# A change to a kernel

A Trainium2 kernel in raw Bass. Each change is traced through the code before it is run; then its result is given, and at the end why.

## The inputs

From the reference program:

~~~python
kernel_name = 'mk_perceiver_d1_seqx_r4_58ed81'
~~~

The reference program's inputs, by name, type and shape:

~~~text
x: float32 [16, 64, 256]
ctx_1024: float32 [16, 1601, 256]
L0_xattn_Wq: float32 [256, 1024]
L0_xattn_Wk: float32 [256, 1024]
L0_xattn_Wv: float32 [256, 1024]
L0_xattn_Wk_ip: float32 [256, 1024]
L0_xattn_Wv_ip: float32 [256, 1024]
L0_xattn_Wk_ap: float32 [256, 1024]
L0_xattn_Wv_ap: float32 [256, 1024]
L0_xattn_Wo: float32 [1024, 256]
L0_xattn_bo: float32 [256]
L0_xattn_rel_k: float32 [33, 64]
L0_xattn_rel_v: float32 [33, 64]
L0_xattn_alpha: float32 []
L0_xattn_beta: float32 []
L0_attn_w_attn: float32 [256, 768]
L0_attn_b_attn: float32 [768]
L0_attn_w_proj: float32 [256, 256]
L0_attn_b_proj: float32 [256]
L0_ffn_gate_w: float32 [8, 256]
L0_ffn_w1: float32 [8, 256, 256]
L0_ffn_b1: float32 [8, 256]
L0_ffn_w2: float32 [8, 256, 256]
L0_ffn_b2: float32 [8, 256]
L0_ffn_w3: float32 [8, 256, 256]
L0_ffn_b3: float32 [8, 256]
L0_ffn_sw1: float32 [512, 256]
L0_ffn_sw2: float32 [512, 256]
L0_ffn_sw3: float32 [256, 512]
~~~

## The kernel

This version passes the check below. Parts that the changes do not touch are left out, as marked.

~~~python
from contextlib import ExitStack
import math
import numpy as np
import concourse.bass as bass
from concourse import mybir
from concourse.alu_op_type import AluOpType as ALU
F32 = mybir.dt.float32
F16 = mybir.dt.float16
ACT = mybir.ActivationFunctionType
X = mybir.AxisListType.X
P = 128
B, NQ, D = 16, 64, 256
T = B * NQ
TT = T // P
KD = D // P
H, HD = 16, 64
INNER = H * HD
PAIRS = H // 2
TXT, IMG, CTX = 77, 16, 1601
TI = TXT + IMG
# ... lines 21 to 31 left out
SA, SW, SP = 16.0, 256.0, 4096.0
EPS = 1e-5
def mm3(pe, out, lhs, rhs, first=True, last=True):
    (lh, ll), (rh, rl) = lhs, rhs
    pe.matmul(out, lh, rh, start=first, stop=False)
    pe.matmul(out, lh, rl, start=False, stop=False)
    return pe.matmul(out, ll, rh, start=False, stop=last)
def split_hi(act, hi, src, scale):
    return act.activation(hi, src, ACT.Copy, scale=scale)
# ... lines 41 to 43 left out
    act.activation(src, src, ACT.Copy, scale=scale).then_inc(scaled[0], 1)
    act.wait_ge(*scaled)
    return act.activation(hi, src, ACT.Copy)
class Mem:
# ... lines 48 to 53 left out
    def sem(self, name):
        handle = self.ctx.enter_context(self.nc.semaphore(name))
        self.sems.append(handle)
        return handle
def make_identity(pool, ident, made):
    pool.memset(ident, 0.0).then_inc(made, 1)
    pool.wait_ge(made, 1)
    pool.affine_select(out=ident, in_=ident, compare_op=ALU.not_equal, fill=1.0, base=0,
                       pattern=[[-1, ident.shape[1]]], channel_multiplier=1).then_inc(made, 1)
class Norm:
# ... lines 64 to 72 left out
    def pool(self, pool):
        pool.memset(self.power[:, :], -0.5).then_inc(self.rstd_ready, 1)
        pool.wait_ge(self.moments_ready, TT)
        pool.tensor_scalar(self.rstd[:, :], self.mean_var[:, :, 1], EPS, None, ALU.add).then_inc(self.rstd_ready, 1)
# ... lines 77 to 84 left out
    def normalize(self, dve, xn, x):
        dve.wait_ge(self.rstd_ready, 3)
        for t in range(TT):
            dve.tensor_scalar(xn[:, t, :], x[:, t, :], self.mean_var[:, t, 0:1], self.rstd[:, t:t + 1],
# ... lines 89 to 96 left out
class AudioContext:
# ... lines 98 to 101 left out
    def load(self, sp, at, tail_at):
        sp.dma_start(self.nat[:, 0:NCH - 1, :], self.ctx[bass.ds(at, (NCH - 1) * P * D)].rearrange("(p c d) -> p c d", p=P, d=D)).then_inc(self.loaded, 16)
# ... lines 104 to 148 left out
def project(nc, m, a, scr, x, ident, audio, rel, queries, context, front):
    qT = front.qT
    xn = m.sb("xn_a", [P, TT, D])
    xnT = [m.sb(f"xnT_a{s}", [P, KD, T], F16) for s in "hl"]
# ... lines 153 to 169 left out
    bank = m.ps("bank_a", [P, 8, 512])
# ... lines 171 to 201 left out
    def _(sp):
        sp.dma_start(x[:, :, :], a["x"].rearrange("(t b) q d -> (b q) t d", b=2)).then_inc(x_loaded, 16)
        for n, name in enumerate(loads):
# ... lines 205 to 210 left out
            if n == 1:
# ... lines 212 to 214 left out
                for c, ab in enumerate(("alpha", "beta")):
# ... lines 216 to 226 left out
        HALF = PAIRS // 2
        for half in range(2):
# ... lines 229 to 232 left out
            sp.wait_ge(job_hi, K + (half + 1) * HALF * NK)
            sp.wait_ge(job_lo, K + (half + 1) * HALF * NK)
            for s in range(2):
                dst = scr["kt"].rearrange("b p (s m j) -> p b s m j", s=2, m=PAIRS)[:, :, s, half * HALF:(half + 1) * HALF, :]
                sp.dma_start(dst, KT[:, :, s, half * HALF:(half + 1) * HALF, :]).then_inc(kt_stored, 16)
        row = 0
        for c, (_, _, _, n) in enumerate(v_chunks):
# ... lines 240 to 258 left out
    def _(pool):
        make_identity(pool, ident[:, :], ident_made)
# ... lines 261 to 298 left out
        src = bank[:, (CT + g) % 8, 0:4 * TI].rearrange("p (k b j) -> p k b j", k=KD, b=2)
        return src[:, :, :, 0:TXT], src[:, :, :, TXT:TI]
    @block.tensor
    def _(pe):
        pe.wait_ge(ident_made, 2)
        for g in range(TT // 2):
            pe.wait_ge(norm.xn_ready, 2 * g + 2)
            for k in range(KD):
                for t in range(2):
                    at = (2 * k + t) * P
                    mm = pe.transpose(bank[:, XN + g, at:at + P], xn[:, 2 * g + t, k * P:(k + 1) * P], ident[:, :])
            mm.then_inc(job_ready, 1)
        pe.wait_ge(ctx_loaded, 32)
        for g in range(B // 2):
            if CT + g >= 8:
                pe.wait_ge(job_lo, CT + g - 7)
            for k in range(KD):
                for b in range(2):
                    at = (2 * k + b) * TI
                    mm = pe.transpose(bank[:, (CT + g) % 8, at:at + TI], ctx_ti[:, 2 * g + b, k * P:(k + 1) * P],
                                      ident[0:TI, 0:TI])
# ... lines 320 to 322 left out
        for i in range(0, PAIRS // 4):
            for u in range(4):
                for n in range(2):
                    job = Q + 2 * u + n
                    pe.wait_ge(job_lo, i * 8 + (job - 7))
                    for k in range(KD):
                        lhs = [w[:, k, bass.ds(i * (4 * P) + u * P, P)] for w in W["Wq"]]
                        rhs = [x_[:, k, n * 512:(n + 1) * 512] for x_ in xnT]
                        mm = mm3(pe, bank[:, job % 8, :], lhs, rhs, k == 0, k == KD - 1)
# ... lines 332 to 334 left out
        for i in range(0, PAIRS):
            for n in range(NK):
                pe.wait_ge(job_lo, i * NK + (K + n - NK + 1))
                name, src = ("Wk", txtT) if n < NK - 1 else ("Wk_ip", imgT)
                for k in range(KD):
                    lhs = [w[:, k, bass.ds(i * P, P)] for w in W[name]]
                    rhs = [(s[:, k, n * G:(n + 1) * G, :] if n < NK - 1 else s[:, k, :, :]).rearrange("p b j -> p (b j)") for s in src]
                    mm = mm3(pe, bank[:, (n + 4) % 8, 0:rhs[0].shape[1]], lhs, rhs, k == 0, k == KD - 1)
                mm.then_inc(job_ready, 1)
        pe.wait_ge(k_loaded, 32)
        pe.transpose(bank[:, REL_BANK, 0:NREL], k_rows[:, :, :].rearrange("r e d -> r (e d)"), ident[0:NREL, 0:NREL]).then_inc(k_turned, 1)
        pe.wait_ge(w_lo, 5)
        pe.wait_ge(w_hi, 5)
        for c, (name, src, at, rows) in enumerate(v_chunks):
            for n in range(2):
                job = V + 2 * c + n
                pe.wait_ge(job_lo, job - 4)
                for k in range(KD):
                    lhs = [s[:, k, :, :].rearrange("p b j -> p (b j)")[:, at:at + rows] for s in src]
                    rhs = [w[:, k, n * 512:(n + 1) * 512] for w in W[name]]
                    mm = mm3(pe, bank[0:rows, (4 + (job - V) % 5) % 8, :], lhs, rhs, k == 0, k == KD - 1)
                mm.then_inc(job_ready, 1)
            g = c - NPREP
            if g in range(PAIRS // 2):
# ... lines 359 to 362 left out
                for u in range(2):
                    for k in range(KD):
                        mm = pe.transpose(bank[:, 1 + g % 2, (2 * u + k) * P:(2 * u + k + 1) * P],
                                          staged[1][:, k, (2 * g + u) * P:(2 * g + u + 1) * P], ident[:, :])
# ... lines 367 to 369 left out
        for p in range(PAIRS):
            if p >= len(FOLD_BANKS):
                pe.wait_ge(front.fold_lo, p + 1 - len(FOLD_BANKS))
            for k in range(KD):
                mm = mm3(pe, bank[:, FOLD_BANKS[p % 3], k * P:(k + 1) * P], [w[:, p, k * P:(k + 1) * P] for w in audio.wkT],
# ... lines 375 to 377 left out
    def _(act):
# ... lines 379 to 413 left out
        for c, (_, _, _, rows) in enumerate(v_chunks):
# ... lines 415 to 424 left out
            if c < NPREP:
                for ps, cs in ctx_chunks(c):
                    ins = split_hi(act, front.ctx_s[0][ps, cs, :], context.nat[ps, cs, :], SA)
                ins.then_inc(front.csplit_hi, 1)
# ... lines 429 to 442 left out
    def _(dve):
# ... lines 444 to 450 left out
        norm.normalize(dve, xn, x)
# ... lines 452 to 455 left out
        for g in range(B // 2):
            dve.wait_ge(job_hi, CT + g + 1)
            for k in range(KD):
                for part, (src, dst) in enumerate(zip(ctx_job(g), (txtT, imgT))):
                    io = [s[:, k, 2 * g:2 * g + 2, :] for s in dst]
                    ins = split_lo(dve, io[1], src[:, k, :, :], io[0], SA)
            ins.then_inc(job_lo, 1)
# ... lines 463 to 478 left out
        for c, (_, _, _, rows) in enumerate(v_chunks):
# ... lines 480 to 486 left out
            if c < NPREP:
                dve.wait_ge(front.csplit_hi, c + 1)
                for ps, cs in ctx_chunks(c):
                    ins = split_lo(dve, front.ctx_s[1][ps, cs, :], context.nat[ps, cs, :], front.ctx_s[0][ps, cs, :], SA)
                ins.then_inc(front.csplit_lo, 1)
# ... lines 492 to 507 left out
        dve.tensor_scalar(gains[:, 0:1], gains[:, 0:1], 1.0, None, ALU.add)
        dve.tensor_scalar(gains[:, 1:2], gains[:, 1:2], 1.0, 1 / SA, ALU.add, ALU.mult)
def cross_attention(nc, m, a, scr, OT, audio, rel, queries, context, front, late, ident):
# ... lines 511 to 536 left out
    S = m.ps("S", [P, SB, 512])
# ... lines 538 to 561 left out
    ta_ready, tc_ready, td_ready = m.sem("text_scores_ready"), m.sem("tprob_turned"), m.sem("text_values_ready")
# ... lines 563 to 591 left out
    def _(sp):
# ... lines 593 to 595 left out
        def load_kt(at):
            sp.dma_start(KTb[:, :, :, :].rearrange("p s m j -> p (s m j)"),
                         flat(scr["kt"], at, P * KT_ROW).rearrange("(p f) -> p f", p=P)).then_inc(kt_loaded, 16)
# ... lines 599 to 651 left out
        def body(b, parity, left):
# ... lines 653 to 658 left out
            for p in range(PAIRS):
# ... lines 660 to 677 left out
                if p == 2 and left:
                    sp.wait_ge(ta_ready, 2 * b + 2)
# ... lines 680 to 692 left out
    def _(pool):
# ... lines 694 to 700 left out
        def prob_lo(r):
# ... lines 702 to 704 left out
            for n, c in enumerate(HALVES):
# ... lines 706 to 719 left out
        def add_relative(b, half):
# ... lines 721 to 723 left out
            pool.tensor_tensor(text, text, Rq[half][:, :, :], ALU.add).then_inc(r_added, 1)
# ... lines 725 to 753 left out
    def _(pe):
        def scores(r, p, parity, n):
            for k in range(KD):
                lhs = [q[:, k, p, :] for q in qf]
                if n < SB - 1:
                    rhs = [c[:, 4 * n:4 * n + 4, k, :] for c in ctxT[parity]]
                    mm = mm3(pe, S[:, n, :], lhs, rhs, k == 0, k == KD - 1)
                else:
                    full = [c[:, 4 * n:NCH - 1, k, :] for c in ctxT[parity]]
                    part = [c[:, NCH - 1, k, 0:TAIL] for c in ctxT[parity]]
                    mm3(pe, S[:, n, 0:3 * P], lhs, full, k == 0, False)
                    mm = mm3(pe, S[:, n, 3 * P:3 * P + TAIL], lhs, part, False, k == KD - 1)
            mm.then_inc(scores_ready, 1)
        def prob_ctx(r, parity, j):
            if j == 0:
                pe.wait_ge(pt_loaded[r % 2], 32 * (r // 2 + 1))
            for c in range(4 * j, 4 * j + 4):
                n = rows_of(c)
                mm = mm3(pe, Ub[:, 0:D], [t[0:n, c, :] for t in PT[r % 2]], [x[0:n, c, :] for x in ctx_s[parity]],
# ... lines 773 to 775 left out
        def turn_u(r):
            pe.wait_ge(u_normed, r + 1)
            for k in range(KD):
                mm = pe.transpose(M0[:, k * P:(k + 1) * P], u_sb[:, k * P:(k + 1) * P], ident[:, :])
            mm.then_inc(ut_ready, 1)
        def project_u(r, p):
            pe.wait_ge(ut_lo, r + 1)
            for k in range(KD):
                mm = mm3(pe, M0[:, 0:P], [w[:, k, p * P:(p + 1) * P] for w in wv], [u[:, k, :] for u in UT],
                         k == 0, k == KD - 1)
            mm.then_inc(proj_ready, 1)
        def fold(p, parity, bank=M0):
            for k in range(KD):
                mm = mm3(pe, bank[:, k * P:(k + 1) * P], [w[:, p, k * P:(k + 1) * P] for w in wkT],
                         [q[:, p, :] for q in BD[parity]])
            mm.then_inc(fold_ready, 1)
        def text_scores(b, half, parity):
# ... lines 793 to 798 left out
            for q in range(4):
                lhs = [BD[parity][s][:, 4 * half + q, :] for s in range(2)]
                mm3(pe, M1[:, q * P:q * P + TI], lhs, [KTb[:, s, 4 * half + q, :] for s in range(2)])
                mm = mm3(pe, M1[:, q * P + TI:q * P + KV], lhs, [t[:, :] for t in rel.kT])
            mm.then_inc(ta_ready, 1)
        def turn_text(b, half):
# ... lines 805 to 810 left out
            for q in range(4):
                mm = pe.transpose(M1[0:KV, q * P:(q + 1) * P], tprob[half][:, :, q], ident[:, :])
            mm.then_inc(tc_ready, 1)
        def text_values(b, half):
# ... lines 815 to 821 left out
            for q in range(4):
                at = (4 * half + q) * P
                mm = mm3(pe, M2[:, q * P:(q + 1) * P], [Vb[:, s, at:at + P] for s in range(2)],
# ... lines 825 to 877 left out
    def _(act):
# ... lines 879 to 893 left out
        def ctx_hi(j, parity):
            for ps, cs in chunks(j):
                ins = split_hi(act, ctx_s[parity][0][ps, cs, :], nat[ps, cs, :], SA)
            ins.then_inc(csplit_hi, 1)
        def fold_hi_(count, p, bank=M0):
# ... lines 899 to 904 left out
        def body(b, parity, left):
            for p in range(PAIRS):
# ... lines 907 to 913 left out
                if p in SCORES_AT:
                    half = SCORES_AT.index(p)
                    act.wait_ge(ta_ready, 2 * b + half + 1)
# ... lines 917 to 934 left out
                if p in QUERIES_AT and left > 1:
                    half = QUERIES_AT.index(p)
                    act.wait_ge(ta_ready, 2 * b + 2)
# ... lines 938 to 947 left out
    def _(dve):
        def row_max(r, n):
            dve.wait_ge(scores_ready, r * 3 + (n + 1))
            dve.tensor_reduce(maxes[:, n:n + 1], S[:, n, 0:width(n)], X, ALU.max).then_inc(maxes_ready, 1)
            if n == SB - 1:
# ... lines 953 to 955 left out
                dve.tensor_scalar(negmax[:, :], top[:, :], -1 / (SA * SA), math.log(SP), ALU.mult, ALU.add).then_inc(negmax_ready, 1)
# ... lines 957 to 965 left out
        def add_heads(b, pairs, src, scale):
            for e in range(2):
                h = slice(e * HD, (e + 1) * HD)
                dst = OT[h, pairs, bass.ds(b * NQ, NQ)]
                ins = dve.scalar_tensor_tensor(out=dst, in0=src[h, :, h], scalar=scale, in1=dst, op0=ALU.mult, op1=ALU.add)
            return ins
# ... lines 972 to 976 left out
        def fold_lo_(count, p, bank=M0):
            dve.wait_ge(fold_hi, count)
            split_lo(dve, qf[1][:, :, p, :], by_k(bank), qf[0][:, :, p, :], SA / (SA * SW)).then_inc(fold_lo, 1)
        def ctx_lo(count, j, parity):
            hi, lo = ctx_s[parity]
            dve.wait_ge(csplit_hi, count)
            for ps, cs in chunks(j):
                ins = split_lo(dve, lo[ps, cs, :], nat[ps, cs, :], hi[ps, cs, :], SA)
            ins.then_inc(csplit_lo, 1)
# ... lines 986 to 989 left out
        def text_sums(b, half):
            n = 2 * b + half + 1
            dve.wait_ge(te_ready, n)
            dve.tensor_reduce(tsum[:, 0, :], tprob[half][:, 0:TXT, :].rearrange("p x m -> p m x"), X, ALU.add)
            dve.tensor_reduce(tsum[:, 1, :], tprob[half][:, TXT:TI, :].rearrange("p x m -> p m x"), X, ALU.add).then_inc(tsum_ready, 1)
# ... lines 995 to 998 left out
        def text_ends(b, half):
            dve.wait_ge(far_ready, 2 * b + half + 1)
            ends = tprob[half][:, TI:KV:NREL - 1, :]
            dve.tensor_reduce(ends, far_prob[:, :, :, :].rearrange("p c x m -> p c m x"), X, ALU.add).then_inc(ends_ready, 1)
# ... lines 1003 to 1051 left out
class OutputWeights:
# ... lines 1053 to 1059 left out
    def piece(self, i):
        if i < 4:
            at = slice(2 * i, 2 * i + 2)
            return self.wo_f[:, at, :], [w[:, at, :] for w in self.wo]
        at = slice((i - 4) * D, (i - 3) * D)
        return self.w_f[:, :, at], [w[:, :, at] for w in self.w]
# ... lines 1066 to 1069 left out
    def pool(self, pool, x):
        pool.tensor_tensor(x[:, :, :], x[:, :, :], self.bo.unsqueeze(1).broadcast_to([P, TT, D]), ALU.add).then_inc(self.xb_ready, 1)
# ... lines 1072 to 1074 left out
        src, dst = self.piece(i)
        split_hi(act, dst[0], src, SW).then_inc(self.hi, 1)
    def vector(self, dve, i):
        src, dst = self.piece(i)
        dve.wait_ge(self.hi, i + 1)
        split_lo(dve, dst[1], src, dst[0], SW).then_inc(self.lo, 1)
def cross_output(nc, m, OT, x, weights, norm):
    O = [m.sb(f"O_{s}", [P, PAIRS, T], F16) for s in "hl"]
    bank = m.ps("out_bank", [P, TT, 512])
# ... lines 1084 to 1086 left out
    EIGHTH = T // 8
# ... lines 1088 to 1097 left out
    def _(dve):
# ... lines 1099 to 1103 left out
        for t in range(TT):
            dve.wait_ge(y_ready, t + 1)
            dve.scalar_tensor_tensor(out=x[:, t, :], in0=bank[:, t, 0:D], scalar=1 / (SA * SW), in1=x[:, t, :],
                                     op0=ALU.mult, op1=ALU.add).then_inc(x_ready, 1)
# ... lines 1108 to 1111 left out
    def _(pe):
        for t in range(TT):
            pe.wait_ge(o_lo, t + 1)
            for k in range(PAIRS):
                mm = mm3(pe, bank[:, t, 0:D], [o[:, k, t * P:(t + 1) * P] for o in O], [w[:, k, :] for w in weights.wo],
                         k == 0, k == PAIRS - 1)
            mm.then_inc(y_ready, 1)
class TurnedTokens:
    def __init__(self, m, name, bank):
        self.T = [m.sb(f"{name}_T{s}", [P, KD, T], F16) for s in "hl"]
        self.bank = bank
        self.ready, self.hi, self.lo = m.sem(name + "_turned"), m.sem(name + "_T_hi"), m.sem(name + "_T_lo")
    def tensor(self, pe, xn, xn_ready, ident):
        for g in range(TT // 2):
            pe.wait_ge(xn_ready, 2 * g + 2)
            for k in range(KD):
                for t in range(2):
                    at = (2 * k + t) * P
                    mm = pe.transpose(self.bank[:, g, at:at + P], xn[:, 2 * g + t, k * P:(k + 1) * P], ident[:, :])
            mm.then_inc(self.ready, 1)
    def io(self, g, s):
        return self.T[s][:, :, g * 2 * P:(g + 1) * 2 * P], self.bank[:, g, :].rearrange("p (k t) -> p k t", k=KD)
# ... lines 1134 to 1142 left out
def self_attention(nc, m, a, x, weights, norm, next_norm, next_weights, ident, used):
# ... lines 1144 to 1153 left out
    xn = m.sb("xn_b", [P, TT, D])
    qk = m.sb("qk_T", [P, 2 * NG, T])
# ... lines 1156 to 1163 left out
    oT = [m.sb(f"self_oT_{s}", [P, KD, T], F16) for s in "hl"]
    swapped = [m.sb(f"xn_b_swapped_{s}", [P, KD, T], F16) for s in "hl"]
    bank = m.ps("self_bank", [P, 8, 512])
# ... lines 1167 to 1195 left out
        for sem in used:
            sp.sem_clear(sem)
    @block.gpsimd
    def _(pool):
# ... lines 1200 to 1210 left out
        for u in range(TT * NG):
# ... lines 1212 to 1218 left out
            if u == 0:
                pool.wait_ge(norm.xn_ready, TT)
                pool.wait_ge(bp_loaded, 16)
                pool.tensor_tensor(x[:, :, :], x[:, :, :], b_p[:, :].unsqueeze(1).broadcast_to([P, TT, D]), ALU.add).then_inc(xb_ready, 1)
        next_norm.pool(pool)
    @block.tensor
    def _(pe):
        turned.tensor(pe, xn, norm.xn_ready, ident)
        pe.wait_ge(b_loaded, 16)
        pe.transpose(bank[:, 4, 0:4], b_rows[:, :], ident[0:4, 0:4]).then_inc(bias_turned, 1)
        pe.wait_ge(turned.lo, TT // 2)
        for job in range(NQK):
# ... lines 1231 to 1235 left out
            for k in range(KD):
                mm = mm3(pe, bank[:, 4 + job % 3, :], [x_[:, k, c * P:(c + 1) * P] for x_ in w],
                         [x_[:, k, n * 512:(n + 1) * 512] for x_ in turned.T], k == 0, k == KD - 1)
            mm.then_inc(qk_ready, 1)
        for job in range(2 * TT):
# ... lines 1241 to 1245 left out
            for k in range(KD):
                lhs = [x_[:, k, t * P:(t + 1) * P] for x_ in (swapped if other else turned.T)]
                mm = mm3(pe, bank[:, job % 2, 0:D], lhs, [x_[:, k, 2 * D:3 * D] for x_ in w], k == 0, k == KD - 1)
# ... lines 1249 to 1259 left out
        def values(u):
# ... lines 1261 to 1264 left out
            for c in range(4):
                mm = pe.transpose(bank[:, T_BANK[u % 2], c * P:(c + 1) * P],
                                  pr[u % AHEAD][:, 2 * c:2 * c + 2, :].rearrange("p h k -> p (h k)"), ident[:, :])
# ... lines 1268 to 1290 left out
        for t in range(TT):
# ... lines 1292 to 1294 left out
            for k in range(KD):
                mm = pe.transpose(bank[:, S_BANK[t % 2], k * P:(k + 1) * P], o_sb[:, t, k * P:(k + 1) * P], ident[:, :])
            mm.then_inc(oT_ready, 1)
        for t in range(TT):
# ... lines 1299 to 1302 left out
            for k in range(KD):
                mm = mm3(pe, bank[:, 6 + t % 2, 0:D], [o[:, k, t * P:(t + 1) * P] for o in oT],
# ... lines 1305 to 1339 left out
    def _(dve):
        norm.normalize(dve, xn, x)
        turned.vector(dve)
        dve.wait_ge(turned.lo, TT // 2)
        for src, dst in zip(turned.T, swapped):
# ... lines 1345 to 1349 left out
        for job in range(2 * TT):
            t, other = divmod(job, 2)
            dve.wait_ge(v_ready, job + 1)
            for e in range(2):
# ... lines 1354 to 1356 left out
                ins = dve.scalar_tensor_tensor(out=vd[h, 2 * t + (e ^ other), :, e, :], in0=src, scalar=1 / (SA * SW), in1=bias,
                                               op0=ALU.mult, op1=ALU.add)
            ins.then_inc(v_out, 1)
# ... lines 1360 to 1369 left out
        def add_up(u):
            t, g = divmod(u, NG)
            dve.wait_ge(exp_ready, u + 1)
            dve.tensor_reduce(total[:, t, g * G:(g + 1) * G], pr[u % AHEAD][:, :, :], X, ALU.add).then_inc(sum_ready, 1)
# ... lines 1374 to 1394 left out
        for t in range(TT):
            dve.wait_ge(y_ready, t + 1)
            dve.scalar_tensor_tensor(out=x[:, t, :], in0=bank[:, 6 + t % 2, 0:D], scalar=1 / (SA * SW), in1=x[:, t, :],
                                     op0=ALU.mult, op1=ALU.add).then_inc(y_added, 1)
# ... lines 1399 to 1401 left out
class ExpertWeights:
    E, HID = 8, 256
# ... lines 1404 to 1410 left out
        self.gate_loaded, self.bias_loaded, self.shared_loaded = m.sem("gate_loaded"), m.sem("bias_loaded"), m.sem("shared_loaded")
        self.expert_loaded = [m.sem(f"expert_loaded{i}") for i in range(2)]
    def load_shared(self, sp, a):
        sp.dma_start(self.shared[:, 0, :].rearrange("p (j d) -> p j d", d=D), a["sw1"].rearrange("(j p) d -> p j d", p=P)).then_inc(self.shared_loaded, 16)
        sp.dma_start(self.shared[:, 1, :].rearrange("p (j d) -> p j d", d=D), a["sw2"].rearrange("(j p) d -> p j d", p=P)).then_inc(self.shared_loaded, 16)
        sp.dma_start(self.shared[:, 2, :].rearrange("p (k i) -> p k i", k=KD), a["sw3"].rearrange("(k p) i -> p k i", p=P)).then_inc(self.shared_loaded, 16)
        sp.dma_start(self.gate_rows[:, :], a["gate_w"]).then_inc(self.gate_loaded, 16)
        for n, b in enumerate(("b1", "b2", "b3")):
            rows = slice(n * self.E * KD, (n + 1) * self.E * KD)
            sp.dma_start(self.bias_rows[rows, :], a[b].rearrange("e (k p) -> (e k) p", p=P)).then_inc(self.bias_loaded, 16)
    def load_expert(self, sp, a, e):
        for n, w in enumerate(self.NAMES):
            sp.dma_start(self.expert[e % 2][:, n, :, :], a[w][e].rearrange("(k p) d -> p k d", p=P)).then_inc(self.expert_loaded[e % 2], 16)
def experts(nc, m, a, scr, x, weights, norm, out, ident):
    E, HID, SHID = 8, 256, 512
    KH, KS = HID // P, SHID // P
    HALF = T // 2
    NU = 2 * E
    xn = m.sb("xn_c", [P, TT, D])
    gate_rows, bias_rows, sf, wf = weights.gate_rows, weights.bias_rows, weights.shared, weights.expert
    gate = [m.sb(f"gate_{s}", [P, KD, E], F16) for s in "hl"]
    bias = m.sb("bias", [P, 3, E, KH])
    before = m.sb("before", [P, E, E])
    gs = m.sb("gate_scores", [P, TT, E])
    gmax, gsum = m.sb("gate_max", [P, TT]), m.sb("gate_sum", [P, TT])
    above = m.sb("above", [P, TT, E, E])
    equal = m.sb("equal", [P, TT, E, E])
    rank = m.sb("rank", [P, TT, E])
    mask = m.sb("mask", [P, TT, E])
    wT = m.sb("gate_T", [E, T])
    mT = m.sb("mask_T", [E, T], F16)
    WB = m.sb("weight_all", [P, E, T])
    MB = m.sb("mask_all", [P, E, T], F16)
    wn = [m.sb(f"expert_{s}", [P, 3, KD, HID], F16) for s in "hl"]
    we = [[m.sb(f"expert_T{s}{i}", [P, 12, P], F16) for s in "hl"] for i in range(3)]
    ws = [m.sb(f"shared_w_{s}", [P, 3, 1024], F16) for s in "hl"]
    ta = [m.sb(f"ta{i}", [P, KH, HALF]) for i in range(2)]
    tb = [m.sb(f"tb{i}", [P, KH, HALF]) for i in range(2)]
    hT = [[m.sb(f"hT_{s}{i}", [P, KH, HALF], F16) for s in "hl"] for i in range(2)]
    acc = m.sb("acc", [P, KD, T])
    sg = m.sb("shared_prod", [P, KS, HALF])
    sh = [m.sb(f"shared_prod_{s}", [P, KS, HALF], F16) for s in "hl"]
    bank = m.ps("ffn_bank", [P, 8, 512])
    turned = TurnedTokens(m, "xn_c", bank)
    gate_loaded, bias_loaded, shared_loaded, wf_loaded = weights.gate_loaded, weights.bias_loaded, weights.shared_loaded, weights.expert_loaded
    consts = m.sem("before_made")
    rows_turned, bias_out, gate_hi, gate_lo = m.sem("rows_turned"), m.sem("bias_out"), m.sem("gate_hi"), m.sem("gate_lo")
    logits_ready, shifted, gexp_ready = m.sem("logits_ready"), m.sem("logits_shifted"), m.sem("gate_exp_ready")
    rank_step = m.sem("rank_step")
    gstep = m.sem("gate_step")
    gates_ready, gT_ready, gT_out, mT_out = m.sem("gates_ready"), m.sem("gate_T_ready"), m.sem("gate_T_out"), m.sem("mask_T_out")
    rows_stored = m.sem("gate_rows_stored")
    all_loaded = [m.sem(f"gates_of_all_loaded{i}") for i in range(3)]
    ws_turned, ws_hi, ws_lo = m.sem("shared_turned"), m.sem("shared_w_hi"), m.sem("shared_w_lo")
    sg_ready, sg_out, su_ready, su_out = m.sem("sg_ready"), m.sem("sg_out"), m.sem("su_ready"), m.sem("su_out")
    sh_hi, sh_lo, sz_ready, sz_out = m.sem("shared_h_hi"), m.sem("shared_h_lo"), m.sem("sz_ready"), m.sem("sz_out")
    we_hi, we_lo = m.sem("expert_w_hi"), m.sem("expert_w_lo")
    we_turned = [m.sem(f"expert_turned{i}") for i in range(3)]
    a_ready, ta_ready, h_ready, h_hi, h_lo = m.sem("a_ready"), m.sem("ta_ready"), m.sem("h_ready"), m.sem("h_hi"), m.sem("h_lo")
# ... lines 1470 to 1478 stand in the diff
                body(i * 4 + v, e + v // 2, v % 2, v // 2, last and v == 3, last)
        for i in range(0, E // 2 - 1):
            pair(i, i * 2, False)
        pair(E // 2 - 1, E - 2, True)
    def next_of(e, half, parity):
        return (e, 1, parity) if half == 0 else (e + 1, 0, 1 - parity)
    @block.sync
    def _(sp):
        def turn_expert(e):
            sp.wait_ge(we_lo, 3 * (e + 1))
            if e >= 3:
                sp.wait_ge(y_ready, 2 * (e - 3) + 2)
            for to, src in zip(we[e % 3], wn):
                sp.dma_start_transpose(to[:, :, :], src[:, :, :, :].rearrange("p n c d -> p (n c d)")).then_inc(we_turned[e % 3], 16)
        for e in range(2):
            turn_expert(e)
            weights.load_expert(sp, a, e + 2)
        sp.wait_ge(gT_out, 1)
        sp.dma_start(scr["gate"], wT[:, :]).then_inc(rows_stored, 16)
        sp.wait_ge(mT_out, 1)
        sp.dma_start(scr["mask"], mT[:, :]).then_inc(rows_stored, 16)
        sp.wait_ge(rows_stored, 32)
        for g, es in enumerate(GROUPS):
            for rows, to in ((scr["gate"], WB), (scr["mask"], MB)):
                src = rows[es, :].rearrange("e t -> (e t)").rearrange("(o f) -> o f", o=1)
                sp.dma_start(to[:, es, :].rearrange("p e t -> p (e t)"), src.broadcast_to([P, src.shape[1]])).then_inc(all_loaded[g], 16)
        for e in range(2, E):
# ... lines 1506 to 1515 stand in the diff
        pool.wait_ge(consts, 1)
        pool.affine_select(out=before[:, :, :], in_=before[:, :, :], compare_op=ALU.is_gt, fill=0.0, base=0,
                           pattern=[[1, E], [-1, E]], channel_multiplier=0).then_inc(consts, 1)
        pool.wait_ge(consts, 2)
        pool.wait_ge(gstep, 6)
        pool.tensor_tensor(equal[:, :, :, :].rearrange("p t e j -> p t (e j)"), equal[:, :, :, :].rearrange("p t e j -> p t (e j)"),
                          before[:, :, :].rearrange("p e j -> p (e j)").unsqueeze(1).broadcast_to([P, TT, E * E]), ALU.mult).then_inc(rank_step, 1)
        pool.wait_ge(rank_step, 1)
        pool.tensor_tensor(above[:, :, :, :].rearrange("p t e j -> p (t e j)"), above[:, :, :, :].rearrange("p t e j -> p (t e j)"),
# ... lines 1525 to 1530 stand in the diff
        units(pool, body)
    def shared_turn(job):
        n, half = divmod(job, 2)
        if n < 2:
            src = [sf[:, n, j * D + half * P:j * D + (half + 1) * P] for j in range(KS)]
        else:
            src = [sf[:, 2, k * SHID + j * P:k * SHID + (j + 1) * P] for j in (2 * half, 2 * half + 1) for k in range(KD)]
        return src, [w[:, n, half * 512:(half + 1) * 512] for w in ws]
    @block.tensor
    def _(pe):
        pe.wait_ge(bias_loaded, 48)
        pe.wait_ge(gate_loaded, 16)
        pe.transpose(bank[:, 4, 0:3 * E * KH], bias_rows[:, :], ident[0:3 * E * KH, 0:3 * E * KH])
        for k in range(KD):
            mm = pe.transpose(bank[:, 4, 64 + k * E:64 + (k + 1) * E], gate_rows[:, k * P:(k + 1) * P], ident[0:E, 0:E])
        mm.then_inc(rows_turned, 1)
        pe.wait_ge(shared_loaded, 48)
        for job in range(6):
            if job == 3:
                turned.tensor(pe, xn, norm.xn_ready, ident)
            if job >= 3:
                pe.wait_ge(ws_lo, job - 2)
            for q, src in enumerate(shared_turn(job)[0]):
                mm = pe.transpose(bank[:, 5 + job % 3, q * P:(q + 1) * P], src, ident[:, :])
            mm.then_inc(ws_turned, 1)
        pe.wait_ge(turned.lo, TT // 2)
        pe.wait_ge(gate_lo, 1)
        pe.wait_ge(bias_out, 2)
        for t in range(TT):
            for k in range(KD):
                mm = mm3(pe, bank[:, 4, t * E:(t + 1) * E], [x_[:, k, t * P:(t + 1) * P] for x_ in turned.T],
                         [g[:, k, :] for g in gate], k == 0, k == KD - 1)
        mm.then_inc(logits_ready, 1)
        pe.wait_ge(ws_lo, 6)
        for n in range(2):
            rhs = [[x_[:, k, n * HALF:(n + 1) * HALF] for x_ in turned.T] for k in range(KD)]
            for j in range(KS):
                at = n * KS + j
                if at >= 2:
                    pe.wait_ge(sg_out, at - 1)
                for k in range(KD):
                    mm = mm3(pe, bank[:, at % 2, :], [w[:, 0, k * SHID + j * P:k * SHID + (j + 1) * P] for w in ws], rhs[k],
                             k == 0, k == KD - 1)
                mm.then_inc(sg_ready, 1)
                if at >= 2:
                    pe.wait_ge(su_out, at - 1)
                for k in range(KD):
                    mm = mm3(pe, bank[:, 2 + at % 2, :], [w[:, 1, k * SHID + j * P:k * SHID + (j + 1) * P] for w in ws], rhs[k],
                             k == 0, k == KD - 1)
                mm.then_inc(su_ready, 1)
            if n:
                pe.wait_ge(sz_out, KD)
            for j in range(KS):
                pe.wait_ge(sh_lo, n * KS + j + 1)
                for k in range(KD):
                    mm = mm3(pe, bank[:, 5 + k, :], [w[:, 2, j * D + k * P:j * D + (k + 1) * P] for w in ws],
                             [h[:, j, :] for h in sh], j == 0, j == KS - 1)
                    if j == KS - 1:
                        mm.then_inc(sz_ready, 1)
        pe.wait_ge(gates_ready, 1)
        pe.wait_ge(sz_out, 2 * KD)
        for n, (src, at) in enumerate(((gs, 6), (mask, 4))):
            for t in range(TT):
                mm = pe.transpose(bank[0:E, at + t // 4, (t % 4) * P:(t % 4 + 1) * P], src[:, t, :], ident[:, :])
            mm.then_inc(gT_ready, 1)
        pe.wait_ge(su_out, 2 * KS)
        def block_of(w, n, k, c):
            return w[:, (2 * n + c) * 2 + k, :]
        def first_two(u, e, half):
            if half == 0:
                pe.wait_ge(we_turned[e % 3], 32 * (e // 3 + 1))
            for n, (at, free, ready) in enumerate(((0, ta_ready, a_ready), (2, tb_ready, b_ready))):
                if not isinstance(u, int) or u > 0:
                    pe.wait_ge(free, u)
                for c in range(KH):
                    for k in range(KD):
# ... lines 1607 to 1618 stand in the diff
        pe.wait_ge(gT_out, 1)
        pe.wait_ge(mT_out, 1)
        def body(u, e, half, parity, very_last, last):
# ... lines 1622 to 1634 stand in the diff
            if n == 0:
                act.wait_ge(wf_loaded[e % 2], 48 * (e // 2 + 1))
                if e:
                    act.wait_ge(we_turned[(e - 1) % 3], 32 * ((e - 1) // 3 + 1))
            split_hi(act, wn[0][:, n, :, :], wf[e % 2][:, n, :, :], SW).then_inc(we_hi, 1)
        act.wait_ge(rows_turned, 1)
        act.activation(bias[:, :, :, :].rearrange("p n e k -> p (n e k)"), bank[:, 4, 0:3 * E * KH], ACT.Copy).then_inc(bias_out, 1)
        act.wait_ge(bias_out, 1)
        act.mul(bias[:, 1, :, :], bias[:, 1, :, :], SA * SW).then_inc(bias_out, 1)
        split_hi(act, gate[0][:, :, :], bank[:, 4, 64:64 + KD * E].rearrange("p (k e) -> p k e", k=KD), SW).then_inc(gate_hi, 1)
        for job in range(6):
            if job == 3:
                turned.scalar(act)
            act.wait_ge(ws_turned, job + 1)
            split_hi(act, shared_turn(job)[1][0], bank[:, 5 + job % 3, :], SW).then_inc(ws_hi, 1)
        act.wait_ge(shifted, 1)
        act.activation(gs[:, :, :], gs[:, :, :], ACT.Exp, scale=1 / (SA * SW)).then_inc(gexp_ready, 1)
        for n in range(2):
            for j in range(KS):
                at = n * KS + j
                act.wait_ge(sg_ready, at + 1)
                if n and j == 0:
                    act.wait_ge(sh_lo, KS)
                act.activation(sg[:, j, :], bank[:, at % 2, :], ACT.Silu, scale=1 / (SA * SW)).then_inc(sg_out, 1)
                act.wait_ge(su_out, at + 1)
                if n and j == 0:
                    act.wait_ge(sz_ready, KD)
                split_hi(act, sh[0][:, j, :], sg[:, j, :], SA).then_inc(sh_hi, 1)
                if j < 3:
                    weights_hi(n, j)
            for k in range(KD):
                act.wait_ge(sz_ready, n * KD + k + 1)
                act.activation(acc[:, k, n * HALF:(n + 1) * HALF], bank[:, 5 + k, :], ACT.Copy, scale=1 / (SA * SW)).then_inc(sz_out, 1)
        act.wait_ge(gT_ready, 1)
        act.activation(wT[:, :], bank[0:E, 6:8, :].rearrange("p a b -> p (a b)"), ACT.Copy, scale=1 / (SA * SW)).then_inc(gT_out, 1)
        act.wait_ge(gT_ready, 2)
        act.activation(mT[:, :], bank[0:E, 4:6, :].rearrange("p a b -> p (a b)"), ACT.Copy, scale=1 / (SA * SW)).then_inc(mT_out, 1)
        def hidden(u, e, half, parity):
            act.wait_ge(ta_ready, u + 1)
            for k in range(KH):
                ins = act.activation(ta[half][:, k, :], ta[half][:, k, :], ACT.Silu, bias=bias[:, 0, e, k:k + 1])
            ins.then_inc(h_ready, 1)
            act.wait_ge(h_ready, u + 1)
            split_hi(act, hT[half][0][:, :, :], ta[half][:, :, :], SA).then_inc(h_hi, 1)
        hidden(0, 0, 0, 0)
        def body(u, e, half, parity, very_last, last):
            if e + 2 < E:
                for n in ((0, 1) if half == 0 else (2,)):
                    weights_hi(e + 2, n)
            if not very_last:
                hidden(u + 1, *next_of(e, half, parity))
        units(act, body)
    @block.vector
    def _(dve):
        def weights_lo(e, n):
            dve.wait_ge(we_hi, e * 3 + (n + 1))
            split_lo(dve, wn[1][:, n, :, :], wf[e % 2][:, n, :, :], wn[0][:, n, :, :], SW).then_inc(we_lo, 1)
        norm.normalize(dve, xn, x)
        dve.wait_ge(gate_hi, 1)
        split_lo(dve, gate[1][:, :, :], bank[:, 4, 64:64 + KD * E].rearrange("p (k e) -> p k e", k=KD), gate[0][:, :, :], SW).then_inc(gate_lo, 1)
# ... lines 1695 to 1707 left out
        dve.tensor_reduce(gsum[:, :], gs[:, :, :], X, ALU.add).then_inc(gstep, 1)
        dve.wait_ge(gstep, 2)
        dve.reciprocal(gsum[:, :], gsum[:, :]).then_inc(gstep, 1)
        dve.wait_ge(gstep, 3)
        dve.tensor_tensor(gs[:, :, :], gs[:, :, :], by_token(gsum[:, :]), ALU.mult).then_inc(gstep, 1)
        dve.wait_ge(gstep, 4)
        own = gs[:, :, :].unsqueeze(3).broadcast_to([P, TT, E, E])
        other = gs[:, :, :].unsqueeze(2).broadcast_to([P, TT, E, E])
        dve.tensor_tensor(above[:, :, :, :], other, own, ALU.is_gt).then_inc(gstep, 1)
        dve.tensor_tensor(equal[:, :, :, :], other, own, ALU.is_equal).then_inc(gstep, 1)
        for n in range(2):
            for j in range(KS):
                at = n * KS + j
                dve.wait_ge(su_ready, at + 1)
                dve.wait_ge(sg_out, at + 1)
                dve.scalar_tensor_tensor(out=sg[:, j, :], in0=bank[:, 2 + at % 2, :], scalar=1 / (SA * SW), in1=sg[:, j, :],
                                         op0=ALU.mult, op1=ALU.mult).then_inc(su_out, 1)
                dve.wait_ge(sh_hi, at + 1)
                split_lo(dve, sh[1][:, j, :], sg[:, j, :], sh[0][:, j, :], SA).then_inc(sh_lo, 1)
                if j < 3:
                    weights_lo(n, j)
            if n == 0:
                dve.wait_ge(rank_step, 2)
                dve.tensor_reduce(rank[:, :, :], above[:, :, :, :], X, ALU.add).then_inc(gstep, 1)
                dve.wait_ge(gstep, 7)
                dve.tensor_scalar(mask[:, :, :], rank[:, :, :], 1.5, None, ALU.is_lt).then_inc(gstep, 1)
                dve.wait_ge(gstep, 8)
                dve.tensor_tensor(gs[:, :, :], gs[:, :, :], mask[:, :, :], ALU.mult).then_inc(gates_ready, 1)
        def at_tokens(tile, e, half):
            t = tile[:, e, half * HALF:(half + 1) * HALF].unsqueeze(1) if isinstance(e, int) else \
                tile[:, bass.ds(e, 1), half * HALF:(half + 1) * HALF]
            return t.broadcast_to([P, KH, HALF])
        def column(n, e, k):
            return bias[:, n, e, k:k + 1] if isinstance(e, int) else bias[:, n, bass.ds(e, 1), k]
        def weigh(u, e, half, first):
            dve.wait_ge(a_ready, u + 1)
            if half == 0 and e < len(GROUPS):
                dve.wait_ge(all_loaded[e], 32)
            dve.tensor_tensor(ta[half][:, :, :], bank[:, 0:2, :], at_tokens(WB, e, half), ALU.mult).then_inc(ta_ready, 1)
            dve.wait_ge(b_ready, u + 1)
            if not first:
                dve.wait_ge(acc_ready, u)
            dve.tensor_tensor(tb[half][:, :, :], bank[:, 2:4, :], at_tokens(WB, e, half), ALU.mult).then_inc(tb_ready, 1)
            dve.wait_ge(tb_ready, u + 1)
            for k in range(KH):
                m_at = MB[:, e, half * HALF:(half + 1) * HALF] if isinstance(e, int) else \
                    MB[:, bass.ds(e, 1), half * HALF:(half + 1) * HALF].squeeze(1)
                ins = dve.scalar_tensor_tensor(out=tb[half][:, k, :], in0=tb[half][:, k, :], scalar=column(2, e, k), in1=m_at,
                                               op0=ALU.add, op1=ALU.mult)
            ins.then_inc(x3_ready, 1)
            dve.wait_ge(h_hi, u + 1)
            split_lo(dve, hT[half][1][:, :, :], ta[half][:, :, :], hT[half][0][:, :, :], SA).then_inc(h_lo, 1)
        dve.sem_inc(yt_ready, 1)
        dve.sem_inc(acc_ready, 1)
        weigh(0, 0, 0, True)
        def body(u, e, half, parity, very_last, last):
            if e + 2 < E:
                for n in ((0, 1) if half == 0 else (2,)):
                    weights_lo(e + 2, n)
# ... lines 1767 to 1782 stand in the diff
          "alpha": "L0_xattn_alpha", "beta": "L0_xattn_beta", "w_attn": "L0_attn_w_attn", "b_attn": "L0_attn_b_attn",
          "w_proj": "L0_attn_w_proj", "b_proj": "L0_attn_b_proj", "gate_w": "L0_ffn_gate_w", "w1": "L0_ffn_w1",
          "b1": "L0_ffn_b1", "w2": "L0_ffn_w2", "b2": "L0_ffn_b2", "w3": "L0_ffn_w3", "b3": "L0_ffn_b3",
          "sw1": "L0_ffn_sw1", "sw2": "L0_ffn_sw2", "sw3": "L0_ffn_sw3"}
def perceiver_layer(nc, a, out):
    scr = {
        "q": nc.dram_tensor("q_scratch", [2, B, P, PAIRS * NQ], F16).ap(),
        "kt": nc.dram_tensor("kt_scratch", [B, P, 2 * PAIRS * TI], F16).ap(),
        "v": nc.dram_tensor("v_scratch", [B * TI, 2 * INNER], F16).ap(),
        "skew_r": nc.dram_tensor("skew_score_scratch", [B, 2, P, 4 * EXT], F32).ap(),
        "skew_p": nc.dram_tensor("skew_prob_scratch", [4, P, 4 * PAD], F32).ap(),
        "gate": nc.dram_tensor("gate_scratch", [8, T], F32).ap(),
        "mask": nc.dram_tensor("mask_scratch", [8, T], F16).ap(),
        "relv": nc.dram_tensor("relv_scratch", [NREL, 2 * INNER], F16).ap(),
    }
    with ExitStack() as whole:
        m = Mem(nc, whole)
        ident = m.sb("ident", [P, P])
        x = m.sb("x_res", [P, TT, D])
        norm_c = Norm(m, "norm_c")
        used = []
        def phase(f, *args):
            with ExitStack() as ctx:
                own = Mem(nc, ctx)
                f(nc, own, *args)
                used.extend(own.sems)
        with ExitStack() as attending:
            keep = Mem(nc, attending)
            r = Mem(nc, attending, "right")
            context, front = AudioContext(r, a["ctx"]), Front(r)
            late = OutputWeights(r, context.nat, front)
            with ExitStack() as streaming:
                s = Mem(nc, streaming, "right")
                audio, rel, queries = AudioWeights(s), RelativeTables(s), QueryDiagonals(s, scr["q"])
                phase(project, a, scr, x, ident, audio, rel, queries, context, front)
                OT = m.sb("OT", [P, PAIRS, T])
                phase(cross_attention, a, scr, OT, audio, rel, queries, context, front, late, ident)
                used.extend(s.sems)
            used.extend(r.sems)
            expert_weights = ExpertWeights(m, OT[:, :, :].rearrange("p m t -> p (m t)"))
            norm_b = Norm(keep, "norm_b")
            phase(cross_output, OT, x, late, norm_b)
            phase(self_attention, a, x, late, norm_b, norm_c, expert_weights, ident, used)
        phase(experts, a, scr, x, expert_weights, norm_c, out, ident)
def kernel(**inputs):
    import concourse.bacc as bacc
    from concourse.bass_utils import run_bass_kernel_spmd
    nc = bacc.Bacc("TRN2", target_bir_lowering=False, num_devices=1)
    arrays, a = {}, {}
    for name, key in INPUTS.items():
        v = np.ascontiguousarray(inputs[key])
        v = v.reshape(1) if v.ndim == 0 else v
        arrays["in_" + name] = v
        a[name] = nc.dram_tensor("in_" + name, v.shape, mybir.dt.from_np(v.dtype), kind="ExternalInput").ap()
    out = nc.dram_tensor("out_x", [B, NQ, D], F32, kind="ExternalOutput").ap()
    perceiver_layer(nc, a, out)
    r = run_bass_kernel_spmd(nc, [arrays], core_ids=[0])
    return r.results[0]["out_x"]
~~~

## The check

Each version is built for the chip and then run in the instruction-level simulator with its race detector on. The run must end, and the outputs must be finite and agree with the reference within bounds. A version can fail by a data race, a semaphore race, a deadlock, NaN or inf, wrong values, a read of memory that it has not written, or a refusal by the build. The simulator fills memory that was never written with NaN and refuses most reads of bytes that still belong to an earlier tile. The race detector takes semaphore waits and drains, with what follows from them, as order. Queue order serves between TensorE's matmuls and transposes, except in the row-tile case below; on another engine it does not order a compute instruction's write after an earlier compute instruction's read, whatever the distance. It also counts as data races, when nothing orders them, two engines on one PSUM bank and 32-partition quadrant, reads included; two matmuls from different row tiles of one tiling mode into one bank and quadrant; and two Pool instructions in which different Q7 cores both read or both write the same 16 partitions, the cores being counted from each operand's start partition. A wait on an engine's compute instruction covers its earlier compute instructions. Most reads of SBUF or PSUM bytes last written under another tensor's name are refused, padding included.

## Change 1, to the kernel above

~~~diff
--- before.py
+++ after.py
@@ -1470,9 +1470,14 @@
     b_ready, tb_ready, x3_ready = m.sem("b_ready"), m.sem("tb_ready"), m.sem("x3_ready")
     y_ready = m.sem("ffn_y_ready")
     yt_ready, acc_ready = m.sem("yt_ready"), m.sem("acc_ready")
-    fin_ready, fin_added, stored = m.sem("fin_ready"), m.sem("fin_added"), m.sem("out_stored")
+    y_last, acc_turned, y_turned = m.sem("last_y_ready"), m.sem("acc_turned"), m.sem("last_y_turned")
+    fin_added, stored = m.sem("fin_added"), m.sem("out_stored")
     block = m.ctx.enter_context(nc.Block())
     GROUPS = (slice(0, 1), slice(1, 2), slice(2, E))
+    OUT_ORDER = (4, 6, 0, 2)
+    by_tile = lambda at: bank[:, at, :].rearrange("p (t d) -> p t d", t=2)
+    def y_bank(u):
+        return 4 + 2 * (u % 2)
     def units(eng, body):
         def pair(i, e, last):
             for v in range(4):
@@ -1506,10 +1511,10 @@
             turn_expert(e)
             if e + 2 < E:
                 weights.load_expert(sp, a, e + 2)
-        for t in range(TT):
-            sp.wait_ge(fin_added, t + 1)
-            sp.dma_start(out.rearrange("(t b) q d -> (b q) t d", b=2)[:, t, :], xn[:, t, :]).then_inc(stored, 16)
-        sp.wait_ge(stored, 16 * TT)
+        for n, t in enumerate(OUT_ORDER):
+            sp.wait_ge(fin_added, n + 2)
+            sp.dma_start(out.rearrange("(t b) q d -> (b q) t d", b=2)[:, t:t + 2, :], xn[:, t:t + 2, :]).then_inc(stored, 16)
+        sp.wait_ge(stored, 16 * len(OUT_ORDER))
     @block.gpsimd
     def _(pool):
         pool.memset(before[:, :, :], 1.0).then_inc(consts, 1)
@@ -1525,6 +1530,8 @@
                           equal[:, :, :, :].rearrange("p t e j -> p (t e j)"), ALU.add).then_inc(rank_step, 1)
         pool.wait_ge(sz_out, 2 * KD)
         def body(u, e, half, parity, very_last, last):
+            if very_last:
+                return
             at = acc[:, :, half * HALF:(half + 1) * HALF]
             pool.wait_ge(yt_ready, u + 2)
             pool.tensor_tensor(at, at, tb[half][:, :, :], ALU.add).then_inc(acc_ready, 1)
@@ -1607,12 +1614,19 @@
                         mm = mm3(pe, bank[:, at + c, :], [block_of(w, n, k, c) for w in we[e % 3]],
                                  [x_[:, k, half * HALF:(half + 1) * HALF] for x_ in turned.T], k == 0, k == KD - 1)
                 mm.then_inc(ready, 1)
+        def turn_out(src, at, ks):
+            last = []
+            for t in range(TT // 2):
+                for k in ks:
+                    mm = pe.transpose(by_tile(at + t // 2)[:, t % 2, k * P:(k + 1) * P], src[:, k, t * P:(t + 1) * P], ident[:, :])
+                last.append(mm)
+            return last
         def last_one(u, e, half):
             pe.wait_ge(h_lo, u + 1)
-            pe.wait_ge(yt_ready, u + 1)
+            pe.wait_ge(yt_ready, max(u, 1))
             for c in range(KD):
                 for k in range(KH):
-                    mm = mm3(pe, bank[:, 6 + c, :], [block_of(w, 2, k, c) for w in we[e % 3]],
+                    mm = mm3(pe, bank[:, y_bank(u) + c, :], [block_of(w, 2, k, c) for w in we[e % 3]],
                              [h[:, k, :] for h in hT[half]], k == 0, k == KH - 1)
             mm.then_inc(y_ready, 1)
         first_two(0, 0, 0)
@@ -1622,13 +1636,22 @@
             if not very_last:
                 ne, nhalf, _ = next_of(e, half, parity)
                 first_two(u + 1, ne, nhalf)
+            if very_last:
+                pe.wait_ge(ta_ready, NU)
+                pe.wait_ge(acc_ready, NU - 1)
+                turn_out(acc[:, :, HALF:T], 0, range(KD))[-1].then_inc(acc_turned, 1)
             last_one(u, e, half)
         units(pe, body)
-        pe.wait_ge(acc_ready, NU + 1)
-        for t in range(TT):
-            for k in range(KD):
-                mm = pe.transpose(bank[:, t, k * P:(k + 1) * P], acc[:, k, t * P:(t + 1) * P], ident[:, :])
-            mm.then_inc(fin_ready, 1)
+        pe.wait_ge(yt_ready, NU)
+        pe.wait_ge(y_last, 1)
+        turn_out(tb[1], 4, (0,))
+        pe.wait_ge(y_last, 2)
+        for mm in turn_out(tb[1], 4, (1,))[1::2]:
+            mm.then_inc(y_turned, 1)
+        pe.wait_ge(tb_ready, NU)
+        pe.wait_ge(acc_ready, NU)
+        for mm in turn_out(acc[:, :, 0:HALF], 2, range(KD))[1::2]:
+            mm.then_inc(acc_turned, 1)
     @block.scalar
     def _(act):
         def weights_hi(e, n):
@@ -1767,16 +1790,28 @@
             if not very_last:
                 ne, nhalf, _ = next_of(e, half, parity)
                 weigh(u + 1, ne, nhalf, False)
+            if very_last:
+                dve.wait_ge(acc_turned, 1)
+                for i in range(2):
+                    ins = dve.tensor_tensor(xn[:, 4 + 2 * i:6 + 2 * i, :], by_tile(i), x[:, 4 + 2 * i:6 + 2 * i, :], ALU.add)
+                ins.then_inc(fin_added, 1)
             dve.wait_ge(y_ready, u + 1)
             dve.wait_ge(x3_ready, u + 1)
             for k in range(KD):
-                ins = dve.scalar_tensor_tensor(out=tb[half][:, k, :], in0=bank[:, 6 + k, :], scalar=column(1, e, k),
+                ins = dve.scalar_tensor_tensor(out=tb[half][:, k, :], in0=bank[:, y_bank(u) + k, :], scalar=column(1, e, k),
                                                in1=tb[half][:, k, :], op0=ALU.add, op1=ALU.mult)
-            ins.then_inc(yt_ready, 1)
+                if very_last:
+                    ins.then_inc(y_last, 1)
+            if not very_last:
+                ins.then_inc(yt_ready, 1)
         units(dve, body)
-        for t in range(TT):
-            dve.wait_ge(fin_ready, t + 1)
-            dve.tensor_tensor(xn[:, t, :], bank[:, t, 0:D], x[:, t, :], ALU.add).then_inc(fin_added, 1)
+        dve.wait_ge(fin_added, 1)
+        for i in range(2):
+            dve.wait_ge(y_turned, i + 1)
+            dve.tensor_tensor(xn[:, 4 + 2 * i:6 + 2 * i, :], by_tile(4 + i), xn[:, 4 + 2 * i:6 + 2 * i, :], ALU.add).then_inc(fin_added, 1)
+        for i in range(2):
+            dve.wait_ge(acc_turned, i + 2)
+            dve.tensor_tensor(xn[:, 2 * i:2 * i + 2, :], by_tile(2 + i), x[:, 2 * i:2 * i + 2, :], ALU.add).then_inc(fin_added, 1)
 INPUTS = {"x": "x", "ctx": "ctx_1024", "Wq": "L0_xattn_Wq", "Wk": "L0_xattn_Wk", "Wv": "L0_xattn_Wv",
           "Wk_ip": "L0_xattn_Wk_ip", "Wv_ip": "L0_xattn_Wv_ip", "Wk_ap": "L0_xattn_Wk_ap", "Wv_ap": "L0_xattn_Wv_ap",
           "Wo": "L0_xattn_Wo", "bo": "L0_xattn_bo", "rel_k": "L0_xattn_rel_k", "rel_v": "L0_xattn_rel_v",
~~~

### Trace

1. Hunks in order.
   - Semaphores: `fin_ready` goes; `y_last`, `acc_turned`, `y_turned` come. New names `OUT_ORDER`, `by_tile`, `y_bank`.
   - SP: four stores of two tiles each instead of eight single ones.
   - Pool: the last unit returns without adding.
   - PE: `turn_out` is new; `last_one` waits `yt_ready` at `max(u, 1)` and writes banks 4,5 or 6,7.
   - PE tail: transposes into banks 0,1 before the last y, then into 4,5, then 2,3.
   - DVE: reads `y_bank(u)`; the last unit adds banks 0,1 into `xn` and increments `y_last`; the tail adds banks 4,5 and 2,3.

2. Unit numbers. `units` loops a Python `range`, `pair(i, ...)` calls `body(i * 4 + v, ...)`, and the last pair has i=3, so u runs 0..15. `NU = 16`. `u % 2` and `max(u, 1)` work on ints. Even u is half 0, odd u is half 1. `very_last` is u=15, half 1, e=7.

3. Does the weaker wait in `last_one` still protect the y banks? `dve.sem_inc(yt_ready, 1)` gives 1, and DVE unit u leaves u+2.
   - u=0: waits 1, writes 4,5.
   - u=1: waits 1, writes 6,7.
   - u=2: waits 2, that is DVE unit 0 finished reading 4,5.
   - u=7: waits 7, unit 5 finished reading 6,7.
   - u=15: waits 15, unit 13 finished.

   Each wait names the previous reader of the same pair, and the increment sits on the k=1 read, which covers k=0. While DVE reads unit u, PE can write only unit u+1, on the other pair.

4. Banks 4,5 are new to the unit loop. Who used them before u=0? Bank 4 held bias rows and logits, then bank 4,5 the mask transposes read by `act.activation(mT..., bank[0:E, 4:6, :]...)`. PE has `pe.wait_ge(gT_out, 1)` and `pe.wait_ge(mT_out, 1)` before the bodies, so both 4,5 and 6,7 are free. Bank 5 shared products were released by `sz_out`, 2 * KD.

5. Did the stronger `yt_ready` wait order anything else? Candidates are hT, ta, tb and we.
   - hT: ACT writes hT[half] for unit u+2 after `ta_ready` u+3. That DVE write waits `a_ready` u+3, from `first_two(u+2)`, issued by PE in body(u+1), after `last_one(u)`. MATMULs complete in program order, so the reads of hT are finished.
   - ta: DVE rewrites ta[half] in weigh(u+2), called in body(u+1). DVE body(u) has waited `y_ready` u+1, and PE had waited `h_lo` u+1, which covers `split_lo` of unit u. ACT's reads end at `h_hi`.
   - tb: weigh(u) waits `acc_ready` u, which is Pool unit u-2.
   - we: SP waits `y_ready` at 2*(e-3)+2, counting both halves of the old expert, unchanged.

6. Pool counts. `acc_ready` starts at 1 from DVE and unit u brings it to u+2. Units 0..14 run, final 16. Half 0 is complete at 16. Half 1 holds units through 13 at 15, and lacks unit 15, which must come through tb[1].

7. PE at u=15. `pe.wait_ge(ta_ready, NU)`: weigh(15), called in DVE body(14), has read banks 0,1. `pe.wait_ge(acc_ready, NU - 1)`: unit 13 added. `turn_out(acc[:, :, HALF:T], 0, range(KD))` handles t=0..3: t=0,1 go to bank 0 at columns 0 and 256, t=2,3 to bank 1, k adding 128. `[-1]` is t=3,k=1, so `acc_turned` 1 means both banks are full. Pool may still run unit 14 on acc columns 0..511; those bytes are disjoint from 512..1023.

8. Is there a cycle? DVE unit 15 waits `acc_turned` 1 first. PE needs for that only weigh(15) and Pool 13, both from DVE bodies 13 and 14. Body 14 waits `y_ready` 15, from `last_one(14)`, which PE issues before body 15. Pool 14 waits `yt_ready` 16, from body 14. No edge returns to DVE body 15.

9. DVE at u=15. `by_tile(i)` is [128,2,256], one PSUM input and x from SBUF; shapes match `xn[:, 4 + 2 * i:6 + 2 * i, :]`. Tokens 512..1023 are tiles 4..7, as placed. PE now writes banks 6,7, other banks. Old PE reads of xn ended in the turning whose results DVE waited for. `fin_added` becomes 1. Then tb[1][:, k] is made from bank 6+k, `y_last` 1 and 2.

10. PE tail, banks 4,5. `yt_ready` 16 means unit 14 has read 4,5. `y_last` 1 releases tb[1][:, 0]; the k=0 blocks go to columns 0 and 256. DVE may be reading bank 7, no shared bank. `y_last` 2, then k=1 blocks; `[1::2]` picks t=1 and t=3, so `y_turned` 1 means bank 4 full and 2 means bank 5 full. Do later fp32 transposes harm earlier columns? `first_mm` clears bits, not data, as the Trainium skill's PSUM page says, and nothing accumulates here.

11. Those `then_inc` calls attach to t=1 after t=2,3 were issued. The increment belongs to the instruction object, so it fires at t=1 completion; no printed line shows the builder refusing this.

12. PE tail, banks 2,3. `tb_ready` 16: weigh(15) has read 2,3. `acc_ready` 16: half 0 complete. t=0,1 fill bank 2, t=2,3 bank 3, `acc_turned` 2 then 3. While PE writes 5 DVE may read 4, while it writes 3 DVE may read 2 or 4,5: never one bank together.

13. DVE tail. The in-place add reads xn written by DVE itself; same-engine RAW needs a wait, and `dve.wait_ge(fin_added, 1)` supplies it, on the second add, covering the first. Values: acc half 1 + x + tb[1] for tiles 4..7; acc half 0 + x for 0..3. All terms appear once. `fin_added` ends at 5.

14. SP waits 2,3,4,5 for tiles 4, 6, 0, 2, matching the DVE order; four stores give 64. Every new semaphore is incremented by one engine in order. No use of `fin_ready` remains in the printed lines. Two extra semaphores net; their total cannot be formed from what is printed.

15. Weighing: nothing unordered, uncounted or unwritten was found. The riskiest new access is the transpose into banks 0,1 while other work is in flight, closed by `pe.wait_ge(ta_ready, NU)`; next the xn reread, closed by `dve.wait_ge(fin_added, 1)`. The forecast is that the version passes.

Verdict before the run: it passes the check (chance of passing: 91 in 100).

### Result

The version passed the check.

## Why change 1 passed

A near version failed with a data race:

~~~text
PsumBankConflict: PSUM bank conflict (core 0): PE WRITE(ffn_bank) and the earlier DVE READ(ffn_bank) both use PSUM bank 7, partitions 0-31, and nothing orders them: the earlier instruction is DVE instruction #2363 and engine PE is only synchronized with DVE instructions through #2362.
[cut]
~~~

From that version to this one:

~~~diff
--- before.py
+++ after.py
@@ -1645,7 +1645,7 @@
         pe.wait_ge(yt_ready, NU)
         pe.wait_ge(y_last, 1)
-        turn_out(tb[1], 6, (0,))
+        turn_out(tb[1], 4, (0,))
         pe.wait_ge(y_last, 2)
-        for mm in turn_out(tb[1], 6, (1,))[1::2]:
+        for mm in turn_out(tb[1], 4, (1,))[1::2]:
             mm.then_inc(y_turned, 1)
         pe.wait_ge(tb_ready, NU)
@@ -1809,5 +1809,5 @@
         for i in range(2):
             dve.wait_ge(y_turned, i + 1)
-            dve.tensor_tensor(xn[:, 4 + 2 * i:6 + 2 * i, :], by_tile(6 + i), xn[:, 4 + 2 * i:6 + 2 * i, :], ALU.add).then_inc(fin_added, 1)
+            dve.tensor_tensor(xn[:, 4 + 2 * i:6 + 2 * i, :], by_tile(4 + i), xn[:, 4 + 2 * i:6 + 2 * i, :], ALU.add).then_inc(fin_added, 1)
         for i in range(2):
             dve.wait_ge(acc_turned, i + 2)
~~~

The tightest place is the PE tail, where `tb[1]` is transposed while DVE is still finishing the last unit. `pe.wait_ge(y_last, 1)` covers only the k=0 `scalar_tensor_tensor`, which reads bank 6. The k=1 read, of bank 7, is not covered until `y_last` 2.

The line that keeps this right is `turn_out(tb[1], 4, (0,))`. Its four transposes fill banks 4 and 5. Their last DVE reader is unit 14, covered by `pe.wait_ge(yt_ready, NU)`: one initial increment plus units 0 to 14 gives 16.

The near version had `turn_out(tb[1], 6, (0,))`. There t=0,1 go to bank 6 and t=2,3 to bank 7, so the k=0 source alone already writes both banks. The message reports a PE write against DVE read #2363 on bank 7, with PE synchronized only through #2362. #2363 is likely the k=1 read and #2362 the k=0 instruction; the message gives no source lines.

The deciding rule is in the PSUM page of the Trainium skill and in the check: two engines on one bank and quadrant need an order, whatever columns they touch. On a chip the near version would risk `PSUM_COLLISION`; not run.

The trace in hindsight. The forecast was right. Step 10 decided it: `yt_ready` 16 frees banks 4 and 5, and "DVE may be reading bank 7, no shared bank" is exactly the overlap on which the near version failed. Step 3 supports it with the alternation of bank pairs. Step 15 ranks the transposes into banks 0 and 1 as riskiest, while the near run points to the `tb[1]` transposes. Step 9 rests the rewrite of `xn` on DVE having waited for the turned tokens, in lines that are left out; the printed `dve.wait_ge(acc_turned, 1)` orders it as well, since a wait on a PE instruction covers the earlier PE reads of `xn`. The pass settles for the checker the build doubt in step 11 about late `then_inc` calls, and the semaphore total left open in step 14.

To carry over. When a wait is split so that one engine starts after the first of two PSUM reads, map every output block of the early work to its bank and check that none falls in the bank of the read still pending.
